# A change to a kernel

A Trainium2 kernel in raw Bass. Each change is traced through the code before it is run; then its result is given, and at the end why.

## The inputs

From the reference program:

~~~python
kernel_name = 'mk_conv_seq_d4_conv_nhwc384_r4_cfc780'
~~~

The reference program's inputs, by name, type and shape:

~~~text
x: float32 [16, 56, 56, 96]
L0_conv_mask_matrix: float32 [1024, 1, 49, 49]
L0_conv_norm1_scale: float32 [96]
L0_conv_norm1_bias: float32 [96]
L0_conv_qkv_w: float32 [96, 288]
L0_conv_qkv_b: float32 [288]
L0_conv_rel_bias_table: float32 [169, 12]
L0_conv_proj_w: float32 [96, 96]
L0_conv_proj_b: float32 [96]
L0_conv_norm2_scale: float32 [96]
L0_conv_norm2_bias: float32 [96]
L0_conv_mlp_w1: float32 [96, 384]
L0_conv_mlp_b1: float32 [384]
L0_conv_mlp_w2: float32 [384, 96]
L0_conv_mlp_b2: float32 [96]
L1_conv_norm1_w: float32 [96]
L1_conv_norm1_b: float32 [96]
L1_conv_qkv_w: float32 [96, 288]
L1_conv_qkv_b: float32 [288]
L1_conv_rel_bias_table: float32 [169, 12]
L1_conv_proj_w: float32 [96, 96]
L1_conv_proj_b: float32 [96]
L1_conv_norm2_w: float32 [96]
L1_conv_norm2_b: float32 [96]
L1_conv_mlp_w1: float32 [96, 384]
L1_conv_mlp_b1: float32 [384]
L1_conv_mlp_w2: float32 [384, 96]
L1_conv_mlp_b2: float32 [96]
L2_conv_norm1_w: float32 [96]
L2_conv_norm1_b: float32 [96]
L2_conv_qkv_w: float32 [288, 96]
L2_conv_qkv_b: float32 [288]
L2_conv_rel_bias_table: float32 [169, 12]
L2_conv_proj_w: float32 [96, 96]
L2_conv_proj_b: float32 [96]
L2_conv_norm2_w: float32 [96]
L2_conv_norm2_b: float32 [96]
L2_conv_fc1_w: float32 [384, 96]
L2_conv_fc1_b: float32 [384]
L2_conv_fc2_w: float32 [96, 384]
L2_conv_fc2_b: float32 [96]
L3_conv_ln1_g: float32 [96]
L3_conv_ln1_b: float32 [96]
L3_conv_qkv_w: float32 [96, 288]
L3_conv_qkv_b: float32 [288]
L3_conv_proj_w: float32 [96, 96]
L3_conv_proj_b: float32 [96]
L3_conv_rpb_table: float32 [169, 4]
L3_conv_ln2_g: float32 [96]
L3_conv_ln2_b: float32 [96]
L3_conv_fc1_w: float32 [96, 384]
L3_conv_fc1_b: float32 [384]
L3_conv_ln3_g: float32 [384]
L3_conv_ln3_b: float32 [384]
L3_conv_fc2_w: float32 [384, 96]
L3_conv_fc2_b: float32 [96]
~~~

## The kernel

This version passes the check below. Parts that the changes do not touch are left out, as marked.

~~~python
import numpy as np
import concourse.bass as bass
from concourse import mybir
from contextlib import ExitStack
F32 = mybir.dt.float32
ALU = mybir.AluOpType
ACT = mybir.ActivationFunctionType
AX = mybir.AxisListType
B, H, W, C = 16, 56, 56, 96
WS, SHIFT = 7, 3
N = WS * WS
NWR = H // WS
PAIRS_IMG = NWR * NWR // 2
ROW2 = 64
TOK = ROW2 + WS * WS
PAIR = 2 * N
IMGS = 4
GROUPS = B // IMGS
NP = IMGS * PAIRS_IMG
QUAD = 4
NQ = NP // QUAD
HID = 4 * C
HC = HID // 128
LAYERS = 4
EPS = 1e-5
HEADS = [12, 12, 12, 4]
KEYROW = 3 * N
# ... lines 28 to 31 left out
KEYS_A, KEYS_B = 2 * N + 25, 2 * N + 24
# ... lines 33 to 35 left out
P = 128
# ... lines 37 to 53 left out
    def __init__(self, index, count, offset=0, pairs=0, pair_count=None):
        self.base, self.count, self.offset = index, count, offset
        self.pairs, self.pair_count = pairs, pair_count
        self.static = isinstance(index, int)
# ... lines 58 to 61 left out
    def pair(self, d):
        return Unit(self.pairs, self.pair_count, self.offset * QUAD + d)
# ... lines 64 to 90 left out
def index_of_bias():
    at = np.stack(np.meshgrid(np.arange(WS), np.arange(WS), indexing="ij")).reshape(2, -1)
# ... lines 93 to 99 left out
    return np.roll(y.reshape(B, H, W, C), (SHIFT, SHIFT), axis=(1, 2))
def packed(inputs):
# ... lines 102 to 104 left out
    qkv, p, m1, m2, last, gains, bias = [], [], [], [], [], [], []
    for l in range(LAYERS):
# ... lines 107 to 122 left out
        rows = np.zeros((P, HEADS[l] * N), np.float32)
# ... lines 124 to 133 left out
def build(nc, d, x_in, out, vs):
    ctx = ExitStack()
    with ctx:
        def sb(name, shape):
            return ctx.enter_context(nc.sbuf_tensor(name, shape, F32))
        def sem(name):
            return ctx.enter_context(nc.semaphore(name))
# ... lines 141 to 143 left out
        rstd = sb("rstd", [PAIR, NP])
# ... lines 145 to 155 left out
        ident = sb("ident", [P, P])
        turn = sb("turn", [TOK, TOK])
# ... lines 158 to 167 left out
        bias = [sb(f"bias{l}", [P, 1 if l == 0 else 4, HEADS[l] * N]) for l in range(LAYERS)]
        xn = sb("xn", [PAIR, QUAD, C])
# ... lines 170 to 177 stand in the diff
        Vb = sb("Vb", [KEYS_B, 2, 2, 3, WIDE_B])
        Vl = sb("Vl", [PAIR, 2, 2, 2, 2 * QUAD * 25])
        rec = sb("rec", [TOK, QUAD * 12])
        Ot = sb("Ot", [TOK, QUAD, C])
# ... lines 182 to 184 left out
        G = sb("G", [P, 2, HC, QUAD * PAIR])
        mv3 = sb("mv3", [PAIR, QUAD, 2])
        sq3 = sb("sq3", [PAIR, QUAD])
# ... lines 188 to 195 stand in the diff
        shift3 = room[:, SHIFTS:SHIFTS + HC * P].rearrange("p (c q) -> p c q", c=HC)
        share3 = room[:, SHIFTS + HC * P:SHIFTS + (HC + 1) * P]
        Kfull = room[:, 0:2 * QUAD * PAIR].rearrange("p (s j n) -> p s j n", s=2, j=QUAD)
        mask4 = G[:, 0, 0, 0:4 * N].rearrange("p (a b) -> p a b", a=4)
        ps = ctx.enter_context(nc.psum_tensor("ps", [P, 8, 512], F32))
# ... lines 201 to 210 left out
        a_xn, a_t1, a_ht, a_v, a_vd, a_k, a_ke, a_q, a_qe = (sem(n) for n in (
            "xn_ready", "xnT_done", "hT_ready", "v_done", "v_dense_ready", "k_done", "k_ready", "q_done", "q_ready"))
        s_vw = sem("v_dense_written")
        s_vb = [sem("v_even_spread"), sem("v_odd_spread")]
        a_mb, a_sc, a_bi, a_mx, a_sub, a_exp, a_pt, a_pte = (sem(n) for n in (
            "bias_masked", "scores_done", "biased", "max_ready", "sub_ready", "exp_ready", "PT_done", "PT_ready"))
        a_pv, a_rec, a_o, a_ot, a_ote, a_y, a_res = (sem(n) for n in (
            "pv_done", "recip_ready", "o_ready", "OT_done", "OT_ready", "y_done", "residual_done"))
        s_mask = [sem("mask_even_loaded"), sem("mask_odd_loaded")]
        a_xc = sem("xn_centred")
# ... lines 221 to 223 left out
        (x_bn, x_agg, x_mv), (a_bn, a_agg, a_mv), (m_bn, m_agg, m_mv) = (
            [sem(f"{when}_{what}") for what in ("bn_stats_done", "bn_aggr_done", "mean_var_kept")]
# ... lines 226 to 235 left out
        m_xn, m_c2, m_t, m_h, m_w1, m_g, m_w2, m_res = (sem(n) for n in (
# ... lines 237 to 239 left out
            "ln3_squares_ready", "ln3_two_parts_added", "ln3_squares_added", "ln3_moments_kept",
            "ln3_mean_squared", "ln3_var_ready", "ln3_var_eps", "ln3_rstd"))
# ... lines 242 to 249 stand in the diff
        OTps = ps[0:C, Z_BANK, 0:QUAD * PAIR]
        Yps = ps[0:PAIR, Z_BANK, 0:QUAD * C]
        LAYER_WAITS = LAYERS * NP
        LAYER_QUADS = LAYERS * NQ
        RSTD_PHASES = 2 * LAYERS - 2
        def quad_steps(eng, base, body, full=4, first=0, last=NQ):
            skew, unroll = 2, 2
            pbase = base * QUAD if isinstance(base, int) else eng.snap(base * QUAD)
            for i in range(first - skew, first + full):
                body(Unit(0, base, i, 0, pbase), i, lambda d: first <= i + d < last)
            with eng.Fori(first + full, last - skew - unroll + 1, unroll) as r:
                n = eng.snap(base + r)
                r4 = eng.snap(r * QUAD)
                n4 = eng.snap(pbase + r4)
# ... lines 264 to 274 left out
        def rolled_steps(eng, base, body, last=NQ - 2):
# ... lines 276 to 305 left out
        def fill(eng, layer):
            base, attend, _, enter, norm, _ = layer(0, 0)
# ... lines 308 to 311 left out
        def all_layers(eng, layer, g):
            of_before = mlp_before = None
            for l in range(LAYERS):
                base, attend, mlp, enter, _, clear = layer(l, g)
# ... lines 316 to 339 left out
        def early(l, i):
            return i.static and i.index < 0
        def turned_at(l, i):
            bank = (4 if i.index == -1 else 0) if early(l, i) else X_BANK
            return ps[0:C, bank, 0:QUAD * PAIR]
# ... lines 345 to 350 left out
        def blocks_of(nh, par, w):
            if nh == 4:
                v = Vl[:, par, w, :, :].rearrange("p a (m j n) -> p a m j n", m=2, j=QUAD)
                return [(PAIR, PAIR * m, 2 * m, v[:, :, m]) for m in range(2)]
            va = Va[:, par, w, :, :].rearrange("p a (m j n) -> p a m j n", m=3, j=QUAD)
            vb = Vb[:, par, w, :, :].rearrange("p a (m j n) -> p a m j n", m=2, j=QUAD)
            out = []
            for m in range(2):
                out.append((KEYS_A, 5 * N * m, 5 * m, va[:, :, m]))
                out.append((KEYS_B, 5 * N * m + KEYS_A, 5 * m + 2, vb[:, :, m]))
            out.append((PAIR, 10 * N, 10, va[0:PAIR, 0:2, 2]))
            return out
# ... lines 363 to 369 left out
        def spread_count(l, g, i, t):
            return g * GROUP_READS + 16 * sum(READS[nh] for nh in HEADS[0:l]) * NQ // 2 + (
                i.index - t + 2) * (8 * READS[HEADS[l]])
        def stand(eng):
            eng.sem_inc(s_stand, 1)
        def waits(eng):
            def wait(s, p):
                if not (p.static and p.index < 0):
                    eng.wait_ge(s, p.done)
# ... lines 379 to 404 left out
        def _(sp):
# ... lines 406 to 415 left out
            for g in range(GROUPS):
                for l in range(LAYERS):
# ... lines 418 to 422 left out
                    def spread(i, j, on):
# ... lines 424 to 449 left out
                        if l == 0 and on(0):
                            masked = g * NP + i.index * QUAD + QUAD
                            sp.wait_ge(a_mb, masked if i.static else sp.snap(masked))
# ... lines 453 to 477 left out
        def _(pool):
# ... lines 479 to 482 left out
            def layer(l, g):
                xb = 0 if isinstance(g, int) else pool.snap((g % 2) * NP, min_val=0, max_val=NP)
                base = 0 if isinstance(g, int) else pool.snap(g * LAYER_QUADS + l * NQ)
# ... lines 486 to 496 left out
                def token_rstd(first, phase):
# ... lines 498 to 500 left out
                    pool.tensor_tensor(rstd[:, four], mv[:, four, 1], eps[:, :], ALU.add).then_inc(s_ve, 1)
                    pool.wait_ge(s_ve, count + 1)
                    stand(pool)
                    pool.tensor_tensor(rstd[:, four], rstd[:, four], neghalf[:, :], ALU.pow).then_inc(s_rstd, 1)
                    if l == LAYERS - 1:
                        minus = mean_count(first)
                        pool.tensor_tensor(nmr[:, four], mv[:, four, 0], negone[:, :], ALU.mult).then_inc(l_neg, 1)
                        pool.wait_ge(s_rstd, count + 1)
                        pool.wait_ge(l_neg, minus)
                        stand(pool)
                        pool.tensor_tensor(nmr[:, four], nmr[:, four], rstd[:, four], ALU.mult).then_inc(l_nmr, 1)
                wait = waits(pool)
                n = HEADS[l] * N
                def masked(quad, j, s):
                    if s == 0:
# ... lines 516 to 533 stand in the diff
                            pool.wait_ge(s_rstd, known if i.static else pool.snap(known))
                            if on(1):
                                wait(a_t1, i + 1)
# ... lines 537 to 547 stand in the diff
                            done = i - 3
                            wait(a_agg, done)
                            stand(pool)
                            pool.tensor_copy(mv[:, bass.ds(done.index * QUAD, QUAD), :],
                                             agg[:, (j + 1) % 2, :, :]).then_inc(a_mv, 1)
# ... lines 553 to 563 stand in the diff
                mwait = waits(pool)
                def mlp(i, j0, on):
# ... lines 566 to 570 left out
                    if on(1):
                        p = i + 1
                        mwait(m_xn, p)
                        v = x[:, bass.ds(xb + p.index * QUAD, QUAD), :]
                        b = c2[0:PAIR, l, :].unsqueeze(1).to_broadcast([PAIR, QUAD, C])
                        pool.tensor_tensor(v, v, b, ALU.add).then_inc(m_c2, 1)
# ... lines 577 to 579 left out
                    if l == LAYERS - 1 and on(0):
                        pool.wait_ge(l_sq, g * NQ + i.index + 1)
                        mwait(m_w2, i - 2)
                        pool.tensor_tensor(Gs[:, s, :], G2[:, 0, :], G2[:, 1, :], ALU.add).then_inc(l_half, 1)
                        pool.wait_ge(l_half, g * NQ + i.index + 1)
                        pool.tensor_tensor(Gs[:, s, :], Gs[:, s, :], G2[:, 2, :], ALU.add).then_inc(l_sum, 1)
# ... lines 586 to 598 left out
        def _(act):
# ... lines 600 to 608 left out
            load(act, bias[0][:, 0, :], d["bias0"])
            load(act, mask4[:, :, :].rearrange("p a b -> p (a b)"), d["mask4"])
            act.dma_start(room[:, 0:STAGED], d["bias"]).then_inc(s_braw, 16)
            act.wait_ge(s_const, n_const[0])
            act.wait_ge(s_memset, 2)
            def layer(l, g):
                xb = 0 if isinstance(g, int) else act.snap((g % 2) * NP, min_val=0, max_val=NP)
                base = 0 if isinstance(g, int) else act.snap(g * LAYER_QUADS + l * NQ)
                wait = waits(act)
                nh = HEADS[l]
                blocks = blocks_count(nh)
                def attend(i, j, on, slots=range(QUAD)):
                    o = (j + 1) % 2
                    def key_slot(a):
# ... lines 623 to 628 stand in the diff
                            act.wait_ge(s_nmr, g * 2 + (1 if i.static and i.index < 4 else 2))
                            if not i.static:
                                stand(act)
                            if on(1):
                                wait(a_t1, i + 1)
# ... lines 634 to 645 stand in the diff
                                key_slot(0)
# ... lines 647 to 661 stand in the diff
                                           ACT.Identity, bias=gb[:, l, 1:2],
                                           scale=gb[:, l, 0:1]).then_inc(a_ht, 1)
                        if s == 3 and on(-1):
# ... lines 665 to 676 stand in the diff
                    s = j0 % 2
                    if on(1):
# ... lines 679 to 681 left out
                        act.activation(h4[0:C, t, :, :].rearrange("p a b -> p (a b)"),
                                       ps[0:C, t, 0:QUAD * PAIR], ACT.Identity,
                                       bias=gb[:, l, 3:4], scale=gb[:, l, 2:3]).then_inc(m_h, 1)
                    if l == LAYERS - 1 and i.static and i.index == -2:
                        act.wait_ge(l_nmr, lbase + NQ // 2)
                        stand(act)
                    if l == LAYERS - 1 and i.static and i.index == 3:
                        act.wait_ge(l_nmr, lbase + NQ)
                        stand(act)
                    if l == LAYERS - 1 and on(2):
                        p = i + 2
                        mwait(m_t, i)
                        for j in range(QUAD):
                            pair = p.index * QUAD + j
                            at = bass.ds(pair, 1)
                            last = act.activation(xn4[:, s, j, :], x[:, xb + pair, :], ACT.Identity,
                                                  bias=nmr[:, at], scale=rstd[:, at])
                        last.then_inc(m_xn, 1)
                    if on(0):
                        mwait(m_w1, i)
                        mwait(m_w2, i - 2)
                        func = ACT.Gelu_apprx_tanh if l == 0 else ACT.Gelu
                        act.activation(G[:, s, :, :], ps[:, 2:2 + HC, 0:QUAD * PAIR], func).then_inc(m_g, 1)
                        if l == LAYERS - 1:
# ... lines 706 to 708 left out
                            act.activation(G2, G[:, s, :, :], ACT.Square).then_inc(l_sq, 1)
# ... lines 710 to 716 left out
        def _(pe):
# ... lines 718 to 727 left out
            def layer(l, g):
                base = 0 if isinstance(g, int) else pe.snap(g * LAYER_QUADS + l * NQ)
                wait = waits(pe)
                nh = HEADS[l]
                blocks = blocks_count(nh)
                Ops = outputs_of(nh)
                def busy(bank, times, wide=512):
                    for _ in range(times):
                        pe.matmul(ps[:, bank, 512 - wide:512], ident[:, :], w2[:, :, :, :].rearrange("p l c n -> p (l c n)")[:, 0:wide], start=True, stop=True)
# ... lines 737 to 745 left out
                def attend(i, j, on, slots=range(QUAD)):
                    t, o = j % 2, (j + 1) % 2
                    def project(dst, which):
                        at = slice(qkv_at(l, which), qkv_at(l, which + 1))
                        return pe.matmul(dst[0:at.stop - at.start, :], wqkv[:, at],
                                         hT[:, :, :, :].rearrange("p j w n -> p (j w n)"), start=True, stop=True)
                    def weigh(par, pairs):
                        pieces = [blocks_of(nh, par, w) for w in range(2)]
                        for p in pairs:
                            for b in range(blocks):
                                for w in range(2):
                                    rows, _, h, v = pieces[w][b]
                                    v = v[:, :, p]
                                    out = Ops[ROW2 * w:ROW2 * w + N, p, h:h + v.shape[1], :]
# ... lines 760 to 810 stand in the diff
                            if l == 0 and s in (0, 2):
                                average_of(g, 1, 0, s // 2)
                        if s == 0 and on(1):
                            wait(a_ht, i + 1)
                            if i.static and i.index == 0:
                                pe.wait_ge(s_ones, g * LAYERS + l + 1)
# ... lines 817 to 828 stand in the diff
                                pe.wait_ge(m_res, base - 1)
                            for p in range(QUAD):
# ... lines 831 to 836 stand in the diff
                            wait(a_o, i - 1)
                            if on(1):
                                wait(a_vd, i + 1)
# ... lines 840 to 856 stand in the diff
                    mwait(m_g, p)
                    mwait(m_res, p - 2)
                    if p.static and p.index == 0:
                        pe.wait_ge(a_res, base + NQ)
                    wide = C if l < LAYERS - 1 else C + 2
                    for j in range(QUAD):
                        for c in range(HC):
                            weights = w2[:, l, c, :] if l < LAYERS - 1 else w3[:, c, :]
                            last = pe.matmul(ps[0:PAIR, 6 + t, wide * j:wide * j + weights.shape[1]],
                                             G[:, t, c, PAIR * j:PAIR * (j + 1)], weights,
                                             start=(c == 0), stop=(c == HC - 1))
                    if l == LAYERS - 1:
                        pe.wait_ge(l_sum, lbase + p.index + 1)
                        for j in range(QUAD):
                            last = pe.matmul(ps[0:PAIR, 6 + t, wide * j + C + 1:wide * (j + 1)],
                                             Gs[:, t, PAIR * j:PAIR * (j + 1)], w3[:, 0, C:C + 1],
                                             start=True, stop=True)
                    last.then_inc(m_w2, 1)
# ... lines 875 to 907 left out
        def _(dve):
            def stats(u, half, at, n, t, bn):
                stand(dve)
                for j in range(n):
                    last = dve.bn_stats(bst[:, t, j, :], x[:, half + (at + j), :])
                last.then_inc(bn, 1)
            def aggregate(u, n, t, bn, ag):
                dve.wait_ge(bn, u.done)
                stand(dve)
                for j in range(n):
                    last = dve.bn_aggr(agg[:, t, j, :], bst[:, t, j, :])
                last.then_inc(ag, 1)
            def keep(u, at, n, t, ag, kept):
                dve.wait_ge(ag, u.done)
                dve.tensor_copy(mv[:, bass.ds(at, n), :], agg[:, t, 0:n, :]).then_inc(kept, 1)
# ... lines 923 to 955 left out
            for l in range(1, LAYERS):
                nh = HEADS[l]
                for v in range(4):
                    last = dve.tensor_tensor(bias[l][:, v, :].rearrange("p (h k) -> p h k", k=N),
# ... lines 960 to 963 left out
            def layer(l, g):
# ... lines 965 to 974 left out
                def image_views(part):
# ... lines 976 to 978 left out
                    pairs = slice(of.start * PAIRS_IMG, of.stop * PAIRS_IMG)
                    imb = imean[:, of].unsqueeze(2).to_broadcast([PAIR, of.stop - of.start, PAIRS_IMG])
                    return of, means, dev, pairs, imb
                def image_sums(group, k, part):
                    of, means, _, _, _ = image_views(part)
# ... lines 984 to 989 left out
                    dve.reduce_sum(isum[:, of], means, axis=AX.X).then_inc(s_avg, 1)
                def image_squares(group, k, part):
                    of, means, dev, pairs, imb = image_views(part)
                    at, ch = norm_index(group, k, part) * 4, norm_index(group, k, part) * 6
                    dve.wait_ge(s_avg, at + 2)
                    stand(dve)
                    dve.tensor_copy(imean[:, of], ps[0:PAIR, norm_bank(k, part), of]).then_inc(s_chain, 1)
                    dve.wait_ge(s_chain, ch + 1)
                    stand(dve)
                    dve.tensor_tensor(dev, means, imb, ALU.subtract).then_inc(s_chain, 1)
                    dve.wait_ge(s_chain, ch + 2)
                    stand(dve)
                    dve.tensor_tensor(vpe[:, pairs], vpe[:, pairs], vpe[:, pairs], ALU.mult).then_inc(s_chain, 1)
                    dve.wait_ge(s_chain, ch + 3)
                    stand(dve)
                    dve.tensor_tensor(vpe[:, pairs], vpe[:, pairs], mv[:, pairs, 1], ALU.add).then_inc(s_chain, 1)
                    dve.wait_ge(s_chain, ch + 4)
                    stand(dve)
                    dve.reduce_sum(isum[:, of], dev, axis=AX.X).then_inc(s_avg, 1)
                def image_var(group, k, part):
                    of, means, _, _, imb = image_views(part)
                    dve.wait_ge(s_avg, norm_index(group, k, part) * 4 + 4)
                    stand(dve)
                    dve.tensor_scalar(ivar[:, of], ps[0:PAIR, norm_bank(k, part), of], EPS, None,
                                      ALU.add).then_inc(s_nm, 1)
                    dve.tensor_copy(means, imb).then_inc(s_chain, 1)
                def image_scale(group, k, part):
                    of, _, dev, pairs, _ = image_views(part)
# ... lines 1018 to 1023 left out
                    if k == 0:
                        dve.scalar_tensor_tensor(nmr[:, pairs], mv[:, pairs, 0], -1.0, vpe[:, pairs], ALU.mult,
                                                 ALU.mult).then_inc(s_nmr, 1)
# ... lines 1027 to 1045 left out
                def clear():
                    dve.memset(ps[:, O_BANK, :], 1.0).then_inc(s_ones, 1)
                    dve.wait_ge(s_ones, g * LAYERS + l + 1)
                    stand(dve)
                def attend(i, j, on, slots=range(QUAD)):
                    t, o = j % 2, (j + 1) % 2
                    dense = Vd[:, 0:QUAD * (C + nh)].rearrange("p (h j n) -> p h j n", j=QUAD, n=dh + 1)[:, :, :, 0:dh]
                    if l > 0 and on(0):
# ... lines 1054 to 1089 stand in the diff
                            dve.reciprocal(rec[:, 0:QUAD * nh], outs[:, :, dh]).then_inc(a_rec, 1)
                            wait(a_rec, i - 1)
                            dve.tensor_tensor(
# ... lines 1093 to 1098 stand in the diff
                                written = (g * LAYER_QUADS + l * NQ + i.index + 1) * 16
# ... lines 1100 to 1113 stand in the diff
                next_count = NQ if known_group else dve.snap((g + 1) * NQ)
                def mlp(i, j0, on):
                    s = j0 % 2
                    o = (s + 1) % 2
                    if l == 0 and i.static:
# ... lines 1119 to 1122 left out
                        if i.index == 2:
                            image_squares(g, 1, 1)
# ... lines 1125 to 1152 left out
                    if last_layer and on(-2):
# ... lines 1154 to 1156 left out
                        for j in range(QUAD):
                            v = x[:, xb + p.index * QUAD + j, :]
                            at = (C + 2) * j
                            last = dve.scalar_tensor_tensor(v, ps[0:PAIR, 6 + s, at:at + C], r3[:, s, j:j + 1], v,
                                                            ALU.mult, ALU.add)
                        last.then_inc(m_res, 1)
                    if last_layer and on(-1):
# ... lines 1164 to 1167 left out
                        mwait(m_w2, p)
                        dve.tensor_copy(mv3[:, :, :], sums[:, :, C:C + 2]).then_inc(l_mv, 1)
                        dve.wait_ge(l_mv, known)
                        dve.tensor_tensor(sq3[:, :], mv3[:, :, 0], mv3[:, :, 0], ALU.mult).then_inc(l_m2, 1)
                        dve.wait_ge(l_m2, known)
                        dve.tensor_tensor(var3[:, :], mv3[:, :, 1], sq3[:, :], ALU.subtract).then_inc(l_var, 1)
                        dve.wait_ge(l_var, known)
                        dve.tensor_scalar(vp3[:, o, :], var3[:, :], 0.0, EPS, ALU.max, ALU.add).then_inc(l_vp, 1)
                    if not last_layer and on(-1):
                        p = i - 1
                        mwait(m_w2, p)
# ... lines 1179 to 1224 left out
~~~

## The check

Each version is built for the chip and then run in the instruction-level simulator with its race detector on. The run must end, and the outputs must be finite and agree with the reference within bounds. A version can fail by a data race, a semaphore race, a deadlock, NaN or inf, wrong values, a read of memory that it has not written, or a refusal by the build. The simulator fills memory that was never written with NaN and refuses most reads of bytes that still belong to an earlier tile.

## Change 1, to the kernel above

~~~diff
--- before.py
+++ after.py
@@ -170,8 +170,8 @@
         hT = sb("hT", [C + 1, QUAD, 2, N])
         QT = sb("QT", [P, 2, QUAD, PAIR])
         room = sb("room", [P, ROOM])
-        S = sb("S", [TOK, 2, 12 * N])
-        mx = sb("mx", [TOK, 2, 12])
+        S = sb("S", [TOK, QUAD, 12 * N])
+        mx = sb("mx", [TOK, QUAD, 12])
         PT = sb("PT", [KEYS_A, 4, 5, PAIR])
         Vd = sb("Vd", [PAIR, QUAD * 12 * 9])
         Va = sb("Va", [KEYS_A, 2, 2, 3, WIDE_A])
@@ -188,8 +188,8 @@
         var3 = sb("var3", [PAIR, QUAD])
         vp3 = sb("vp3", [PAIR, 2, QUAD])
         r3 = sb("r3", [PAIR, 2, QUAD])
-        masked_bias = G[0:TOK, :, :, :].rearrange("p a b c -> p (a b c)")[:, 0:24 * N].rearrange(
-            "p (s h n) -> p s h n", s=2, h=12)
+        masked_bias = G[0:TOK, :, :, :].rearrange("p a b c -> p (a b c)")[:, 0:QUAD * 12 * N].rearrange(
+            "p (s h n) -> p s h n", s=QUAD, h=12)
         Kbd = room[:, 0:2 * QUAD * 2 * KEYROW].rearrange("p (s j w a n) -> p s j w a n", s=2, j=QUAD, w=2, a=3)
         G2 = room[:, SQUARES:SQUARES + HC * QUAD * PAIR].rearrange("p (c q) -> p c q", c=HC)
         Gs = QT[:, :, :, :].rearrange("p s j q -> p s (j q)")
@@ -242,8 +242,9 @@
         s_w3 = sem("ln3_weights_scaled")
         s_w3ps = sem("ln3_weight_sums_done")
         block = ctx.enter_context(nc.Block())
-        Sps = ps[0:TOK, 0:4, 0:KEYROW]
-        Sps4 = ps[0:TOK, 0:4, 0:N]
+        def scores_of(nh, s):
+            wide = KEYROW if nh == 12 else N
+            return ps[0:TOK, 0:4, wide * (s % 2):wide * (s % 2 + 1)]
         PT_BANK = 4
         O_BANK, Z_BANK, X_BANK = 5, 6, 7
         Vps = ps[0:PAIR, Z_BANK, 0:4 * C]
@@ -516,18 +517,23 @@
                         loaded = (g * NQ + quad.index - j % 2 + 2) * 16
                         pool.wait_ge(s_mask[j % 2], loaded if quad.static else pool.snap(loaded))
                     masks_of = mask0[:, j % 2, s, :].unsqueeze(1).to_broadcast([TOK, 12, N])
-                    pool.tensor_tensor(masked_bias[:, s % 2, :, :],
+                    pool.tensor_tensor(masked_bias[:, s, :, :],
                                        bias[0][0:TOK, 0, :].rearrange("p (h k) -> p h k", k=N), masks_of,
                                        ALU.add).then_inc(a_mb, 1)
                 def attend(i, j, on, slots=range(QUAD)):
+                    def below(p):
+                        wait(a_mx, i.pair(p))
+                        v = S[:, p, 0:n].rearrange("p (h k) -> p h k", k=N)
+                        m = mx[:, p, 0:HEADS[l]].unsqueeze(2).to_broadcast([TOK, HEADS[l], N])
+                        pool.tensor_tensor(v, v, m, ALU.subtract).then_inc(a_sub, 1)
                     for s in slots:
-                        if l == 0 and s < 3 and on(0):
-                            masked(i, j, s + 1)
-                        if l == 0 and s == 3 and on(1):
-                            if early(l, i) and not isinstance(g, int):
-                                pool.wait_ge(m_w2, base - 1)
-                            masked(i + 1, j + 1, 0)
-                        if s == 0 and l > 0 and on(2):
+                        if s == 0 and on(0):
+                            below(0)
+                            if l == 0:
+                                wait(a_bi, i.pair(-1))
+                                masked(i, j, 3)
+                            below(1)
+                        if s == 1 and l > 0 and on(2):
                             ahead = i + 2
                             four = bass.ds(ahead.index * QUAD, QUAD)
                             known = (g * RSTD_PHASES + 2 * l - 2) * NQ + ahead.index + 1
@@ -537,11 +543,24 @@
                             pool.tensor_tensor(xn[:, :, :], x[:, bass.ds(xb + ahead.index * QUAD, QUAD), :],
                                                mv[:, four, 0:1].to_broadcast([PAIR, QUAD, C]),
                                                ALU.subtract).then_inc(a_xc, 1)
-                        if on(0):
-                            wait(a_mx, i.pair(s))
-                            v = S[:, s % 2, 0:n].rearrange("p (h k) -> p h k", k=N)
-                            m = mx[:, s % 2, 0:HEADS[l]].unsqueeze(2).to_broadcast([TOK, HEADS[l], N])
-                            pool.tensor_tensor(v, v, m, ALU.subtract).then_inc(a_sub, 1)
+                            wait(a_xc, i + 2)
+                            pool.tensor_tensor(xn[:, :, :], xn[:, :, :],
+                                               rstd[:, bass.ds((i + 2).index * QUAD, QUAD)].unsqueeze(2)
+                                               .to_broadcast([PAIR, QUAD, C]), ALU.mult).then_inc(a_xn, 1)
+                        if l == 0 and s == 2 and on(1):
+                            if early(l, i) and not isinstance(g, int):
+                                pool.wait_ge(m_w2, base - 1)
+                            wait(a_bi, i.pair(1))
+                            masked(i + 1, j + 1, 0)
+                            masked(i + 1, j + 1, 1)
+                        if s == 3 and on(0):
+                            below(2)
+                            below(3)
+                        if l == 0 and s == 3 and on(1):
+                            if early(l, i) and not isinstance(g, int):
+                                pool.wait_ge(m_w2, base)
+                            wait(a_bi, i.pair(2))
+                            masked(i + 1, j + 1, 2)
                         if l == 0 and s == 3 and i.static and i.index == NQ - 1:
                             image_rstd(g, 1, 0)
                         if s == 2 and on(-3):
@@ -553,11 +572,6 @@
                             if l > 0:
                                 wait(a_mv, done)
                                 token_rstd(Unit(done.index * QUAD, None), 2 * l - 1)
-                        if s == 0 and l > 0 and on(2):
-                            wait(a_xc, i + 2)
-                            pool.tensor_tensor(xn[:, :, :], xn[:, :, :],
-                                               rstd[:, bass.ds((i + 2).index * QUAD, QUAD)].unsqueeze(2)
-                                               .to_broadcast([PAIR, QUAD, C]), ALU.mult).then_inc(a_xn, 1)
                 def enter():
                     if l == 0:
                         pool.sem_inc(a_xc, NQ)
@@ -623,6 +637,14 @@
                         return act.activation(
                             Kbd[:, o, :, :, a, :].rearrange("p j w n -> p (j w) n"),
                             keys_at(l, i).rearrange("p (g n) -> p g n", n=N), ACT.Copy, scale=kmask[:, a:a + 1])
+                    def rise(quad, p):
+                        wait(a_sub, quad.pair(p))
+                        act.activation(S[:, p, 0:nh * N], S[:, p, 0:nh * N], ACT.Exp).then_inc(a_exp, 1)
+                    def turned(quad, p):
+                        rows = KEYS_A if nh == 12 else PAIR
+                        wait(a_pt, quad.pair(p))
+                        act.activation(PT[0:rows, p, 0:blocks, :].rearrange("p b q -> p (b q)"),
+                                       ps[0:rows, PT_BANK, 0:blocks * PAIR], ACT.Copy).then_inc(a_pte, 1)
                     for s in slots:
                         if l == 0 and s == 0 and on(2):
                             ahead = i + 2
@@ -634,12 +656,10 @@
                             at = bass.ds(ahead.index * QUAD, 1)
                             act.activation(xn[:, :, :], x[:, bass.ds(xb + ahead.index * QUAD, QUAD), :],
                                            ACT.Identity, bias=nmr[:, at], scale=vpe[:, at]).then_inc(a_xn, 1)
-                        e = (s + 1) % 2
-                        prior = i.pair(s - 1)
-                        has_prior = on(-1) if s == 0 else on(0)
-                        if has_prior:
-                            wait(a_sub, prior)
-                            act.activation(S[:, e, 0:nh * N], S[:, e, 0:nh * N], ACT.Exp).then_inc(a_exp, 1)
+                        if s == 0 and on(-1):
+                            rise(i - 1, 2)
+                            rise(i - 1, 3)
+                            turned(i - 1, 2)
                         if s == 0 and on(1):
                             wait(a_k, i + 1)
                             if nh == 12:
@@ -647,15 +667,23 @@
                             else:
                                 act.activation(Kfull[:, o, :, :].rearrange("p j n -> p (j n)"), keys_at(l, i),
                                                ACT.Copy).then_inc(a_ke, 1)
-                        if s == 1 and nh == 12 and on(1):
-                            key_slot(1)
+                        if s == 1 and on(-1):
+                            turned(i - 1, 3)
+                        if s == 1 and on(0):
+                            rise(i, 0)
                         if s == 1 and on(1):
                             wait(a_q, i + 1)
                             act.activation(QT[:, o, :, :].rearrange("p j n -> p (j n)"),
                                            queries_at(l, i), ACT.Copy,
                                            scale=float(C // nh) ** -0.5).then_inc(a_qe, 1)
+                        if s == 2 and on(0):
+                            rise(i, 1)
+                            turned(i, 0)
                         if s == 2 and nh == 12 and on(1):
+                            key_slot(1)
                             key_slot(2).then_inc(a_ke, 1)
+                        if s == 3 and on(0):
+                            turned(i, 1)
                         if s == 3 and on(2):
                             wait(a_t1, i + 2)
                             act.activation(hT[0:C, :, :, :].rearrange("p j w n -> p (j w n)"), turned_at(l, i),
@@ -665,12 +693,6 @@
                             wait(a_ot, i - 1)
                             act.activation(OT[0:C, :, :].rearrange("p j n -> p (j n)"), OTps,
                                            ACT.Copy).then_inc(a_ote, 1)
-                        if has_prior:
-                            rows = KEYS_A if nh == 12 else PAIR
-                            wait(a_pt, prior)
-                            act.activation(
-                                PT[0:rows, (s + 3) % 4, 0:blocks, :].rearrange("p b q -> p (b q)"),
-                                ps[0:rows, PT_BANK, 0:blocks * PAIR], ACT.Copy).then_inc(a_pte, 1)
                 mwait = waits(act)
                 lbase = g * NQ
                 def mlp(i, j0, on):
@@ -760,51 +782,49 @@
                                     last = pe.matmul(out, PT[0:rows, p, b, N * w:N * (w + 1)], v,
                                                      start=(nh == 4 or b % 2 == 0), stop=True, skip_group_check=True)
                         return last
-                    for s in slots:
-                        e = (s + 1) % 2
-                        prior, before = i.pair(s - 1), i.pair(s - 2)
-                        if isinstance(g, int):
-                            busy(2, 2 if s in (0, 3) else 1)
-                        if i.static and i.index == 0 and s == 1:
-                            busy(4, 3)
-                        if on(0):
-                            if s == 0:
-                                wait(a_ke, i)
-                                wait(a_qe, i)
-                            wait(a_bi, prior)
+                    def score(pairs):
+                        for s in pairs:
+                            out = scores_of(nh, s)
                             for k in range(4):
                                 rows = slice(GRP * k, GRP * (k + 1))
                                 for w in range(2):
                                     q = QT[rows, t, s, 0:ROW2] if w == 0 else QT[rows, t, s, N:PAIR]
                                     to = slice(0, ROW2) if w == 0 else slice(ROW2, TOK)
                                     if nh == 12:
-                                        keys, out = Kbd[rows, t, s, w, :, :].rearrange("p a n -> p (a n)"), Sps[to, k, :]
+                                        keys = Kbd[rows, t, s, w, :, :].rearrange("p a n -> p (a n)")
                                     else:
-                                        keys, out = Kfull[rows, t, s, N * w:N * (w + 1)], Sps4[to, k, :]
-                                    last = pe.matmul(out, q, keys, start=True, stop=True)
+                                        keys = Kfull[rows, t, s, N * w:N * (w + 1)]
+                                    last = pe.matmul(out[to, k, :], q, keys, start=True, stop=True)
                             last.then_inc(a_sc, 1)
-                        if s == 3 and on(2):
-                            if early(l, i) and i.index == -1:
-                                busy(4, 1)
-                            wait(a_xn, i + 2)
-                            if on(1) and not early(l, i):
-                                wait(a_ke, i + 1)
-                            for p in range(QUAD):
-                                last = pe.transpose(turned_at(l, i)[:, PAIR * p:PAIR * (p + 1)], xn[:, p, :],
-                                                    ident[0:PAIR, 0:PAIR])
-                            last.then_inc(a_t1, 1)
-                        if s == 3 and on(0):
-                            wait(a_pte, i.pair(1))
-                            wait(a_o, i - 1)
-                            spread = spread_count(l, g, i, t)
-                            pe.wait_ge(s_vb[t], spread if i.static else pe.snap(spread))
-                            weigh(t, (0, 1))
+                    def turn_pair(quad, p):
+                        wait(a_pte, quad.pair(p - 1))
+                        if i.static and i.index == 0 and p > 0:
+                            busy(4, 1)
+                        if i.static and on(-1) and not on(1):
+                            busy(4, 1, 256)
+                        wait(a_exp, quad.pair(p))
+                        for b, (rows, at, _, _) in enumerate(blocks_of(nh, 0, 0)):
+                            last = pe.transpose(ps[0:rows, PT_BANK, PAIR * b:PAIR * b + TOK],
+                                                S[:, p, at:at + rows], turn[:, :])
+                        last.then_inc(a_pt, 1)
+                    for s in slots:
+                        if isinstance(g, int):
+                            busy(2, 2 if s in (0, 3) else 1)
+                        if i.static and i.index == 0 and s == 1:
+                            busy(4, 3)
+                        if s == 0 and on(0):
+                            wait(a_ke, i)
+                            wait(a_qe, i)
+                            wait(a_bi, i.pair(-1))
+                            score((0, 1))
                         if s == 0 and on(-2):
                             wait(a_ote, i - 2)
                             for p in range(QUAD):
                                 last = pe.matmul(Yps[:, C * p:C * (p + 1)], OT[:, p, :], wp[:, l, :],
                                                  start=True, stop=True)
                             last.then_inc(a_y, 1)
+                        if s == 0 and on(-1):
+                            turn_pair(i - 1, 2)
                         if i.static and on(0) and not on(1):
                             if l > 0 or s == 0:
                                 busy(X_BANK, 1, 392)
@@ -817,12 +837,16 @@
                                 if l > 0:
                                     pe.wait_ge(m_res, base)
                             project(keys_at(l, i), 1).then_inc(a_k, 1)
+                        if s == 0 and on(-1):
+                            turn_pair(i - 1, 3)
                         if s == 1 and on(1):
                             wait(a_res, i - 2)
                             project(queries_at(l, i), 0).then_inc(a_q, 1)
                         if s == 1 and on(-1):
                             wait(a_pte, (i - 1).pair(3))
                             weigh(o, (2, 3)).then_inc(a_pv, 1)
+                        if s == 1 and on(0):
+                            turn_pair(i, 0)
                         if s == 2 and on(1):
                             wait(a_qe, i + 1)
                             if early(l, i) and not isinstance(g, int):
@@ -831,6 +855,20 @@
                                 last = pe.matmul(Vps[:, C * p:C * (p + 1)], hT[:, p, :, :].rearrange("p w n -> p (w n)"),
                                                  wqkv[:, qkv_at(l, 2):qkv_at(l, 2) + C], start=True, stop=True)
                             last.then_inc(a_v, 1)
+                        if s == 2 and on(0):
+                            wait(a_bi, i.pair(1))
+                            score((2, 3))
+                            turn_pair(i, 1)
+                        if s == 3 and on(2):
+                            if early(l, i) and i.index == -1:
+                                busy(4, 1)
+                            wait(a_xn, i + 2)
+                            if on(1) and not early(l, i):
+                                wait(a_ke, i + 1)
+                            for p in range(QUAD):
+                                last = pe.transpose(turned_at(l, i)[:, PAIR * p:PAIR * (p + 1)], xn[:, p, :],
+                                                    ident[0:PAIR, 0:PAIR])
+                            last.then_inc(a_t1, 1)
                         if s == 3 and on(-1):
                             if i.static and not on(0):
                                 busy(1, 1)
@@ -840,17 +878,12 @@
                             for p in range(QUAD):
                                 last = pe.transpose(ps[0:C, Z_BANK, PAIR * p:PAIR * p + TOK], Ot[:, p, :], turn[:, :])
                             last.then_inc(a_ot, 1)
-                        if on(-1) if s == 0 else on(0):
-                            wait(a_pte, before)
-                            if i.static and i.index == 0 and s > 1:
-                                busy(4, 1)
-                            if i.static and on(-1) and not on(1):
-                                busy(4, 1, 256)
-                            wait(a_exp, prior)
-                            for b, (rows, at, _, _) in enumerate(blocks_of(nh, 0, 0)):
-                                last = pe.transpose(ps[0:rows, PT_BANK, PAIR * b:PAIR * b + TOK],
-                                                    S[:, e, at:at + rows], turn[:, :])
-                            last.then_inc(a_pt, 1)
+                        if s == 3 and on(0):
+                            wait(a_pte, i.pair(1))
+                            wait(a_o, i - 1)
+                            spread = spread_count(l, g, i, t)
+                            pe.wait_ge(s_vb[t], spread if i.static else pe.snap(spread))
+                            weigh(t, (0, 1))
                 mwait = waits(pe)
                 lbase = g * NQ
                 def second(p, t):
@@ -1054,36 +1087,44 @@
                         low = 2 * ((i.index % NWR + 1) // NWR)
                         if not i.static:
                             low = dve.snap(low, min_val=0, max_val=2)
+                    def bias_and_max(s):
+                        u = i.pair(s)
+                        if l == 0:
+                            b = masked_bias[:, s, :, :].rearrange("p h k -> p (h k)")
+                            dve.wait_ge(a_mb, g * NP + u.index + 1)
+                            if not i.static:
+                                stand(dve)
+                        else:
+                            b = bias[l][0:TOK, bass.ds(low, 2), :][:, s // 3, :]
+                        dst = S[:, s, 0:n].rearrange("p (g n) -> p g n", g=4)
+                        wait(a_sc, i.pair(s // 2 * 2 + 1))
+                        dve.tensor_tensor(dst, scores_of(nh, s), b.rearrange("p (g n) -> p g n", g=4),
+                                          ALU.add).then_inc(a_bi, 1)
+                        wait(a_bi, u)
+                        dve.reduce_max(mx[:, s, 0:nh], S[:, s, 0:n].rearrange("p (h k) -> p h k", k=N),
+                                       axis=AX.X).then_inc(a_mx, 1)
                     for s in slots:
-                        e = s % 2
                         if l == 0 and i.static and i.index == NQ - 1:
                             if s == 0:
                                 image_sums(g, 1, 0)
                             if s == 3:
                                 image_var(g, 1, 0)
-                        if on(0):
-                            u = i.pair(s)
-                            if l == 0:
-                                b = masked_bias[:, e, :, :].rearrange("p h k -> p (h k)")
-                                dve.wait_ge(a_mb, g * NP + u.index + 1)
-                                if not i.static:
-                                    stand(dve)
-                            else:
-                                b = bias[l][0:TOK, bass.ds(low, 2), :][:, s // 3, :]
-                            dst = S[:, e, 0:n]
-                            scores = Sps if nh == 12 else Sps4
-                            b, dst = (b.rearrange("p (g n) -> p g n", g=4),
-                                      dst.rearrange("p (g n) -> p g n", g=4))
-                            wait(a_sc, u)
-                            dve.tensor_tensor(dst, scores, b, ALU.add).then_inc(a_bi, 1)
-                            wait(a_bi, u)
-                            dve.reduce_max(mx[:, e, 0:nh], S[:, e, 0:n].rearrange("p (h k) -> p h k", k=N),
-                                           axis=AX.X).then_inc(a_mx, 1)
+                        if s == 0 and on(-3):
+                            if not (i.static and i.index < 5):
+                                wait(a_mv, i - 5)
+                            aggregate(i - 3, QUAD, o, a_bn, a_agg)
+                        if s == 0 and on(0):
+                            bias_and_max(0)
                         if s == 0 and on(-2):
                             wait(a_y, i - 2)
                             v = x[:, bass.ds(xb + (i - 2).index * QUAD, QUAD), :]
                             dve.tensor_tensor(v, Yps.rearrange("p (a c) -> p a c", c=C), v,
                                               ALU.add).then_inc(a_res, 1)
+                        if s == 0 and on(0):
+                            bias_and_max(1)
+                        if s == 1 and on(-2):
+                            wait(a_res, i - 2)
+                            stats(i - 2, xb, (i - 2).index * QUAD, QUAD, t, a_bn)
                         if s == 1 and on(-1):
                             wait(a_pv, i - 1)
                             outs = Ops.rearrange("p j h n -> p (j h) n")
@@ -1093,6 +1134,8 @@
                                 Ot[:, :, :].rearrange("p j (h n) -> p (j h) n", n=dh), outs[:, :, 0:dh],
                                 rec[:, 0:QUAD * nh].unsqueeze(2).to_broadcast([TOK, QUAD * nh, dh]),
                                 ALU.mult).then_inc(a_o, 1)
+                        if l == 0 and i.static and i.index == NQ - 1 and s == 1:
+                            image_squares(g, 1, 0)
                         if s == 2 and on(1):
                             wait(a_v, i + 1)
                             if on(0):
@@ -1100,14 +1143,10 @@
                                 dve.wait_ge(s_vw, written if i.static else dve.snap(written))
                             made = Vps.rearrange("p (j h n) -> p h j n", j=QUAD, n=dh)
                             dve.tensor_copy(dense, made).then_inc(a_vd, 1)
-                        if s == 3 and on(-2):
-                            wait(a_res, i - 2)
-                            if not (i.static and i.index < 4):
-                                wait(a_mv, i - 4)
-                            stats(i - 2, xb, (i - 2).index * QUAD, QUAD, t, a_bn)
-                            aggregate(i - 2, QUAD, t, a_bn, a_agg)
-                        if l == 0 and i.static and i.index == NQ - 1 and s == 1:
-                            image_squares(g, 1, 0)
+                        if s == 2 and on(0):
+                            bias_and_max(2)
+                        if s == 3 and on(0):
+                            bias_and_max(3)
                 mwait = waits(dve)
                 lbase = 0 if known_group else dve.snap(g * NQ)
                 last_layer = l == LAYERS - 1
~~~

### Trace

1. The hunks, in order.
- `S`, `mx`, `masked_bias` (a view of `G`): 2 slots become `QUAD`.
- `scores_of`: banks 0 to 3, column offset `wide * (s % 2)`.
- Pool: `masked` writes slot `s`; `below(p)`; new `a_bi`, `m_w2` waits; the `xn` multiply moves to `s == 1`.
- ACT: `rise`, `turned`; `key_slot(1)` moves to `s == 2`.
- PE: `score((0, 1))` at s0, `score((2, 3))` at s2, `turn_pair`; `xn` transposes and `weigh(t, (0, 1))` move within s3.
- DVE: `bias_and_max`; `stats` moves to s1, `aggregate(i - 3, ...)` to s0.

2. Space. `S` grows by 2·588·4 = 4704 B and `mx` by 96 B per partition; the total cannot be formed, since allocations are left out. `masked_bias` takes 2352 words, and `G` has 2·3·392 = 2352, an exact fit. Scores end at column 294 of 512.

3. Per-engine order in step i. P(i,p) is pair p of quad i.
- PE s0: score(0,1), Y(i-2), turn(i-1,2), K(i+1), turn(i-1,3). s1: Q(i+1), weigh(i-1; 2,3), turn(i,0). s2: V(i+1), score(2,3), turn(i,1). s3: xnT(i+2), OtT(i-1), weigh(i; 0,1).
- ACT s0: rise(i-1,2), rise(i-1,3), turned(i-1,2), key0. s1: turned(i-1,3), rise(i,0), Q copy. s2: rise(i,1), turned(i,0), key1, key2. s3: turned(i,1), hT, OT.
- DVE s0: aggregate(i-3), bm0, res(i-2), bm1. s1: stats(i-2), rec, o(i-1). s2: vd(i+1), bm2. s3: bm3.
- Pool s0: below0, masked(i,3), below1. s1: xn. s2: masked(i+1; 0,1), keep(i-3). s3: below2, below3, masked(i+1,2).

4. Does a wait close a cycle? `turn(i-1,2)` needs `a_exp`, from `rise(i-1,2)`, from Pool `below(2)` of step i-1, which is earlier work. aside, `turn(i-1,3)` needs `turned(i-1,2)`, which needs the previous turn and stands behind `rise(i-1,3)` on ACT, from `below(3)` of step i-1. `turn(i,0)` needs `turned(i-1,3)` and `rise(i,0)`, from `below0`, bm0 and score(0,1). Res(i-2) needs Y(i-2), issued right after score. `score((2,3))` waits for bm1, which lies behind aggregate(i-3), bm0 and res. At l == 0, bm0(i) needs `masked(i,0)` from Pool s2 of step i-1, which waits `a_bi` of P(i-1,1). bm3 needs `masked(i,3)` from s0. bm2(i+1) needs `masked(i+1,2)`, behind `below(3)` of step i, which needs bm3(i). All of these point backwards.

5. Counts. `a_mb` rises in the order (i,0),(i,1),(i,2),(i,3), with (i,3) in step i s0 ahead of (i+1,0) in s2, so `g * NP + u.index + 1` still names the pair. First trip, i = -1: `i.pair(1)` and `i.pair(2)` are static with negative index and are skipped; three masks go out. At i = 0 mask 4 follows, so quad 0 totals 4, matching SP's `masked = ... + QUAD`. At i = 31 `on(1)` is false and only `masked(31,3)` issues: 128 = NP. `a_exp`, `a_pt`, `a_pte` run 2,3 of i-1 and then 0,1 of i, also in pair order.

6. Score banks against DVE reads. The Trainium skill, "PSUM — Partial Sum Buffer", makes any two engines in one bank and quadrant a collision whatever the columns. bm0 and bm1 wait `i.pair(s // 2 * 2 + 1)`, so both pairs are written before any read. `score((2,3))` waits `a_bi` P(i,1), `score((0,1))` waits P(i,-1), the last read of the previous quad. `start=True` clears bits only, and nothing accumulates here. Closed.

7. `busy(2, ...)` writes bank 2 under `isinstance(g, int)`. Pool treats that case as `base = 0`, `xb = 0`, and `fill` calls `layer(0, 0)`, with `early` steps at negative index; scores exist only from `on(0)`. Whether static g also reaches steps with `on(0)` is in lines left out.

8. `busy(4, ...)` writes `PT_BANK`. In `turn_pair` it follows `wait(a_pte, quad.pair(p - 1))`, so the last ACT read of bank 4 is done. `busy(4, 3)` at i = 0, s1 precedes turn(0,0), and no `turned` of this layer has run yet. At i = 0 s2, p = 1: the wait covers `turned(0,0)`. At i = -1, hT reads bank 4 after `a_t1`, which follows the busy in matmul order.

9. `S[:, p]` rewrite by bm(i,p) against turn(i-1,p). bm0 and bm1 follow `a_sc` of score(0,1) in step i, issued after turn(i-1,0/1) on PE. bm2 and bm3 follow score(2,3) at s2, after turn(i-1,2/3) at s0. The same page states that matmuls complete in program order, so `a_sc` covers those reads. `mx[:, p]` was read by below(i-1,p), before `a_sub`, `a_exp`, the turn and then `a_sc`.

10. `PT[:, p]` rewrite. turned(i,0) waits turn(i,0), after weigh(i-1; 0,1) in step i-1 s3. turned(i-1,2) in step i waits a turn issued after weigh(i-2; 2,3) in step i-1 s1. Weigh(i; 0,1) waits `a_pte` P(i,1). Ordered by `a_pt`.

11. `masked_bias` slots within the layer. Slot 3 waits `a_bi` P(i,-1), slots 0 and 1 wait P(i,1), slot 2 waits P(i,2): each is the last reader.

12. `masked_bias` against `G`. Slots 0 and 1 are `G[:, 0]`, slots 2 and 3 are `G[:, 1]`. The last MLP quad, 31, has t = 1. Slots 0 and 1 wait `m_w2 >= base - 1` (quad 30), slot 2 waits `base` (quad 31), and slot 3 comes later on Pool. The `Square` read of `G` precedes `l_sq`, `l_sum` and `m_w2`. In the other direction, the Gelu write follows `m_w1`, downstream of residuals that follow the bias reads; the overlap of layer 0's MLP with its attention tail is in lines left out. Quad 0's Gelu writes `G[:, 0]`, which was already aliased; quad 1's follows it on ACT.

13. `bst` and `agg`. stats(i-2) writes `bst[t]` in step i s1. Step i+1 s0 runs `aggregate(i - 3, QUAD, o, ...)` for that quad, and o there equals the earlier t. Pool copies `agg[:, (j + 1) % 2]` at s2 of that step, the same slot. Rewriting `agg[o]` waits `a_mv` i-5, two quads back. Quad 31 aggregates at step 34; Pool's `on(-3)` already needs that step. Does stats(i) overwrite `bst[t]` while aggregate(i-2) still reads? That aggregate runs one step earlier on DVE. Pool saw its `a_agg` at s2 before below2, which leads through `a_exp`, turn(…,2) and later PE work to waits that DVE makes before stats (`a_sc` or, in the tail, `a_pv`). For step i+2's stats: aggregate sat in step i+1 s0, Pool waits in i+1 s2, below2 in s3, turn in i+2 s0, which comes after score(0,1) and Y. So this chain does not reach stats at s1. The order then rests on DVE's in-order queue and on `wait(a_res, i - 2)`, an increment from a later DVE instruction, which the engine completes after the aggregate.

14. `xn` multiply directly follows the subtract with `wait(a_xc, i + 2)`; `s_rstd` and `a_t1` waits stay ahead. `a_ke` still rides on key2, after key1 in ACT's strict FIFO. Key0 at s0 writes `Kbd[o]`, last read by score(2,3) of step i-1, before K(i+1) and `a_k`.

15. Z bank: Y at s0, Q, V, OtT keep their relative order and waits. Y(i-2) waits `a_ote`; vd still precedes OtT through `a_vd`.

16. No printed line shows a fault. The riskiest new access is Pool's write of slots 2 and 3 into `G[:, 1]`, closed by `pool.wait_ge(m_w2, base)`; the `busy(2)` case and the MLP overlap depend on omitted lines. The forecast is a pass, with a data race the likeliest alternative.

Verdict before the run: it passes the check (chance of passing: 57 in 100).

### Result

The version failed with a data race.

~~~text
PsumBankConflict: PSUM bank conflict (core 0): DVE READ(ps) and the earlier PE WRITE(ps) both use PSUM bank 6, partitions 0-31, and nothing orders them: the earlier instruction is PE instruction #4209 and engine DVE is only synchronized with PE instructions through #4183.
Prior Instruction I-13390 :  PE Matmult out=[dt.float32@ps_set+3072:[[4096, 128], [1, 392]]] in=[dt.float32@hT_set:[[392, 97], [1, 392]], dt.float32@wqkv_set+352:[[1408, 97], [1, 128]]] start_tensor_calc=True stop_tensor_calc=True tile_size=(128, 128) tile_position=(0, 0)  update:S[q_done]++1
Current Instruction I-23626 : DVE TensorCopy wait:S[v_done]>=R[DVE_tmp_23623] out=[dt.float32@Vd_set:[[432, 98], [9, 48], [1, 8]]] in=[dt.float32@ps_set+3072:[[4096, 98], [8, 12], [96, 4], [1, 8]]]  update:S[v_dense_ready]++1
~~~

## Trying a fix

The layer-1 query projection (`wqkv_set+352`, PE #4209) writes bank 6, which DVE's `tensor_copy(dense, made)` reads. DVE is synchronized with PE only through #4183, which fits V(0)'s end at i = -1. The code then issues one `busy`, four transposes, sixteen score matmuls, K(1), three `busy` and Q(1): 26 instructions, hence 4209. At i = 0, `wait(a_res, i - 2)` is skipped, as is OtT's `a_vd` wait at i = -1. The old score(0,1) waited `a_bi` P(0,0), behind vd(0) on DVE, before Q(1). `score((0, 1))` waits only the skipped `i.pair(-1)`, which set the fault off. Q(1) needs `a_vd` of quad 0, so the wait belongs directly before it. Q(2) is already behind `a_bi` P(0,3); later ones have `a_res`.

~~~diff
--- before.py
+++ after.py
@@ -842,4 +842,5 @@
                         if s == 1 and on(1):
                             wait(a_res, i - 2)
+                            wait(a_vd, i)
                             project(queries_at(l, i), 0).then_inc(a_q, 1)
                         if s == 1 and on(-1):
~~~

Q(i+1) now follows the copy of V(i) in every layer, and the wait is skipped at i = -1. No cycle arises: vd(i) needs V(i), issued a step earlier, and the next `a_vd` increment follows V(i+1), which comes after the wait. No space is added. The run stopped in layer 1, so group transitions, Pool's `m_w2` wait for `base`, and the later `aggregate` beside the MLP in layers 1 to 3 remain untested; a hidden second fault is the main risk. Chance of passing: 60 in 100.

The patched version passed the check.

The run confirms that `wait(a_vd, i)` closes the reported conflict and that no second fault stops this version. The patched version was not run on a chip. It cures the fault and gives up nothing of the change. For i ≥ 1 the wait repeats an order already there. "26 instructions, hence 4209" counts only the printed `attend` work, so it guesses that the left-out lines interleave nothing. "`score((0, 1))` waits only the skipped `i.pair(-1)`" is too strong: it also waits `a_ke` and `a_qe`, but ACT signals these for K(0) and Q(0), and nothing printed puts them behind the copy of V(0).

## Why change 1 failed

`wait` in `waits` issues nothing for a static negative index, so a guard on quad i-2 orders nothing in the first steps. Before the change, `wait(a_bi, prior)` stood at every slot; at s1 of step 0 it held back Q as well as the scores. The Trainium skill, "PSUM — Partial Sum Buffer", makes two engines in one bank and quadrant at once a collision error with wrong reads. A Q write that lands before the copy replaces V, so a chip is exposed too, though only if DVE lags.

The trace in hindsight. Step 15 went wrong: "Z bank: Y at s0, Q, V, OtT keep their relative order and waits." It checked the waits printed beside those matmuls and did not apply the skip of negative static indices to `wait(a_res, i - 2)`. It tested "vd still precedes OtT", but not the V copy against the next Q write.

Step 6 looked at the `a_bi` waits as guards of banks 0 to 3 only. Listing what else the removed per-slot wait ordered, with step 3's table for i = -1 and 0, would have exposed the gap. Step 16's "No printed line shows a fault" is therefore false. The doubts of steps 7, 12 and 13 concern lines that the patched version keeps, and it passed.

To carry over. When a change merges or moves a per-slot wait on one engine, list every later instruction that the wait also held back, and recheck each PSUM bank and buffer that it protected, above all in the first trips, where waits on negative static indices are skipped.
